# A change to a kernel

A Trainium2 kernel in Tile. Each change is traced through the code before it is run; then its result is given, and at the end why.

## The inputs

From the reference program:

~~~python
kernel_name = 'mk_perceiver_d4_seqx_r4_ac1f24'
~~~

The reference program's inputs, by name, type and shape:

~~~text
x: float32 [16, 64, 256]
ctx_768: float32 [16, 1024, 192]
mask_BxS2_bk0: bool [16, 1024]
L0_xattn_Wq: float32 [256, 256]
L0_xattn_Wk: float32 [256, 192]
L0_xattn_Wv: float32 [256, 192]
L0_xattn_Wo: float32 [256, 256]
L0_attn_ln_w: float32 [256]
L0_attn_ln_b: float32 [256]
L0_attn_in_proj_w: float32 [1288, 256]
L0_attn_conv_w: float32 [768, 4]
L0_attn_conv_b: float32 [768]
L0_attn_dt_bias: float32 [8]
L0_attn_A_log: float32 [8]
L0_attn_D: float32 [8]
L0_attn_norm_w: float32 [512]
L0_attn_out_proj_w: float32 [256, 512]
L0_ffn_gate_w: float32 [8, 256]
L0_ffn_up_w: float32 [8, 256, 256]
L0_ffn_up_b: float32 [8, 256]
L0_ffn_down_w: float32 [8, 256, 256]
L0_ffn_down_b: float32 [8, 256]
L0_ffn_sh_up_w: float32 [256, 256]
L0_ffn_sh_up_b: float32 [256]
L0_ffn_sh_down_w: float32 [256, 256]
L0_ffn_sh_down_b: float32 [256]
L1_xattn_Wq: float32 [256, 512]
L1_xattn_Wk: float32 [192, 512]
L1_xattn_Wv: float32 [192, 512]
L1_xattn_Wo: float32 [512, 256]
L1_xattn_bo: float32 [256]
L1_attn_norm_w: float32 [256]
L1_attn_in_proj_w: float32 [1024, 256]
L1_attn_in_proj_b: float32 [1024]
L1_attn_conv_w: float32 [512, 512, 4]
L1_attn_conv_b: float32 [512]
L1_attn_out_proj_w: float32 [256, 512]
L1_attn_out_proj_b: float32 [256]
L1_attn_A_log: float32 [512, 16]
L1_attn_D_param: float32 [512]
L1_attn_dt: float32 [512]
L1_attn_B_param: float32 [512, 16]
L1_attn_C_param: float32 [512, 16]
L1_ffn_gate_w: float32 [8, 256]
L1_ffn_w1: float32 [8, 256, 1024]
L1_ffn_b1: float32 [8, 1024]
L1_ffn_w2: float32 [8, 1024, 256]
L1_ffn_b2: float32 [8, 256]
L2_xattn_Wq: float32 [256, 512]
L2_xattn_Wk: float32 [192, 512]
L2_xattn_Wv: float32 [192, 512]
L2_xattn_Wo: float32 [512, 256]
L2_xattn_bo: float32 [256]
L2_attn_in_proj_w: float32 [1024, 256]
L2_attn_conv_w: float32 [512, 1, 4]
L2_attn_conv_b: float32 [512]
L2_attn_x_proj_w: float32 [48, 512]
L2_attn_dt_proj_w: float32 [512, 16]
L2_attn_dt_proj_b: float32 [512]
L2_attn_A_log: float32 [512, 16]
L2_attn_D: float32 [512]
L2_attn_norm_w: float32 [512]
L2_attn_out_proj_w: float32 [256, 512]
L2_ffn_gate_w: float32 [8, 256]
L2_ffn_correction_bias: float32 [8]
L2_ffn_Wg: float32 [8, 256, 128]
L2_ffn_Wu: float32 [8, 256, 128]
L2_ffn_Wd: float32 [8, 128, 256]
L2_ffn_Wg_s: float32 [256, 128]
L2_ffn_Wu_s: float32 [256, 128]
L2_ffn_Wd_s: float32 [128, 256]
L3_xattn_ln_x_g: float32 [192]
L3_xattn_ln_x_b: float32 [192]
L3_xattn_ln_l_g: float32 [256]
L3_xattn_ln_l_b: float32 [256]
L3_xattn_qn_g: float32 [64]
L3_xattn_kn_g: float32 [64]
L3_xattn_Wq: float32 [256, 256]
L3_xattn_Wkv: float32 [512, 192]
L3_xattn_Wlkv: float32 [512, 256]
L3_xattn_Wo: float32 [256, 256]
L3_xattn_bo: float32 [256]
L3_attn_Wq: float32 [256, 256]
L3_attn_Wk: float32 [256, 256]
L3_attn_Wv: float32 [256, 256]
L3_attn_Wo: float32 [256, 256]
L3_ffn_wg: float32 [256, 8]
L3_ffn_w1: float32 [8, 256, 1024]
L3_ffn_b1: float32 [8, 1024]
L3_ffn_w2: float32 [8, 1024, 256]
L3_ffn_b2: float32 [8, 256]
~~~

## The kernel

This version passes the check below. Parts that the changes do not touch are left out, as marked.

~~~python
from contextlib import ExitStack
import concourse.bass as bass
import concourse.tile as tile
from concourse import bass_utils, mybir
from concourse._compat import with_exitstack
from concourse.masks import make_identity
F32 = mybir.dt.float32
U8 = mybir.dt.uint8
AF = mybir.ActivationFunctionType
ALU = mybir.AluOpType
AX = mybir.AxisListType
PSUM = bass.MemoryType.PSUM
P = 128
B, TQ, D = 16, 64, 256
N = B * TQ
# ... lines 16 to 21 left out
        self.at, self.n = {}, 0
# ... lines 23 to 55 left out
class Net:
    def __init__(self, ctx, tc, a):
# ... lines 58 to 61 left out
        self.resid = ctx.enter_context(tc.tile_pool(name="resid", bufs=1))
# ... lines 63 to 80 left out
        self.xnT = self.resid.tile([P, 2, N], F32, name="xnT")
# ... lines 82 to 126 left out
    def col(self, name, i=0, n=1, p=P):
        lo, hi = COLS.at[name]
        return self.pcol[:p, lo + i : lo + i + n]
    def cols(self, name):
# ... lines 131 to 157 left out
    def mm(self, out, lhsT, rhs, start=True, stop=True):
        self.in_order(self.nc.tensor.matmul(out, lhsT=lhsT, rhs=rhs, start=start, stop=stop))
# ... lines 160 to 239 left out
    def xattn_direct(self, L):
# ... lines 241 to 248 left out
        with ExitStack() as es:
# ... lines 250 to 302 left out
            def project(b, piece):
# ... lines 304 to 306 left out
                c0, c1 = ctxs[b]
# ... lines 308 to 318 left out
            def projected(b, piece, ps):
                c0, c1 = ctxs[b]
                if piece < 2:
                    ms = slice(piece * P, (piece + 1) * P)
                    for n in range(2):
                        rows = slice(n * 64, (n + 1) * 64)
# ... lines 325 to 329 left out
                for i in range(2):
                    for n in range(2):
                        rows, jj = slice(n * 64, (n + 1) * 64), 2 * jh + i
# ... lines 333 to 354 left out
            def exps(ps, nm):
                pr = thr.tile([P, S], F32, tag="pr", name="pr", bufs=4)
                sm = self.small.tile([P, 1], F32, tag="sm", name="sm", bufs=4)
                act.activation(pr, ps, AF.Exp, bias=nm, accum_out=sm)
# ... lines 359 to 379 left out
            def keep(b):
# ... lines 381 to 383 left out
                act.mul(out, src[:, :, 1, :], side[:, 1:2])
# ... lines 385 to 402 left out
            steps = [(b, c) for b in range(B) for c in range(4)]
# ... lines 404 to 410 left out
            for i, (b, c) in enumerate(steps):
                ahead = steps[i + 1] if i + 1 < len(steps) else None
# ... lines 413 to 455 left out
    def xattn_folded(self, L):
# ... lines 457 to 465 left out
        with ExitStack() as es:
# ... lines 467 to 477 left out
            def norm(g):
                ts = slice(4 * g, 4 * g + 4)
# ... lines 480 to 488 left out
            def norm_T(g):
                for c, copy in enumerate((dve.tensor_copy, act.copy)):
# ... lines 491 to 493 left out
                    copy(self.xnT[:, c, g * 512 : (g + 1) * 512], ps)
            def queries(g, m, ahead=None):
                tok = slice(g * T, (g + 1) * T)
                qT = qTs[g, m] = two.tile([P, T], F32, tag="qT", name="qT", bufs=5)
                ps = bank("psq") if ahead is None else ahead
                for k in range(2):
                    self.mm(ps[:, :T], wq[:, k, m * P : (m + 1) * P], self.xnT[:, k, tok], k == 0, k == 1)
                if ahead is None:
                    dve.tensor_scalar(qT, ps[:, :T], float(DK**-0.5), None, ALU.mult)
                else:
                    act.mul(qT, ps[:, :T], float(DK**-0.5))
            def fold(g, m, other=False, early=False):
# ... lines 506 to 514 left out
                for i in range(2):
                    for hh in range(2):
                        r = slice(hh * DK, (hh + 1) * DK)
# ... lines 518 to 537 left out
            def scores(b, h, between):
                if h == 0:
                    load(b)
                c0, c1 = ctxs[b]
                qw = qws[b // G, h]
                pss = [bank("pss") for _ in range(4)]
                def score(k, u, i, rows, start, stop):
                    for qa in range(4):
                        self.mm(
                            pss[k][qa * 32 : (qa + 1) * 32, u * 256 : (u + 1) * 256],
                            qw[rows, i, b % G, k, u * 32 : (u + 1) * 32],
                            (c0, c1)[i][rows, :, qa, :],
# ... lines 550 to 552 left out
                for k in range(4):
                    for u in range(2):
                        score(k, u, 0, slice(0, P), u == 0, False)
                if between:
                    between()
                for kk in (0, 2):
                    for u in range(2):
                        for k in (kk, kk + 1):
                            score(k, u, 1, slice(k % 2 * 64, k % 2 * 64 + 64), False, u == 1)
# ... lines 562 to 577 left out
            def exps(pss, m):
                prs = [thr.tile([P, 4, 256], F32, tag="pr", name="pr", bufs=4) for _ in range(2)]
                sm = self.small.tile([P, 8], F32, tag="sm", name="sm", bufs=4)
                for i in range(8):
                    act.activation(
# ... lines 583 to 585 left out
                        bias=m[:, i : i + 1],
# ... lines 587 to 593 left out
            def shares(prs, sm, i):
                for k in range(4):
# ... lines 596 to 598 left out
                    else:
                        act.mul(prs[i][:, k, :], prs[i][:, k, :], c)
# ... lines 601 to 605 left out
            def values(b, js, cols=slice(0, 512)):
                if js[0] == 0 and cols.start == 0:
                    outs[b] = [ps_o.tile([P, 512], F32, tag="o0", name="o0"), None]
                for j in js:
                    pT = pTs[b][:, j].rearrange("p q x -> p (q x)")
                    self.mm(outs[b][0][:, cols], cxs[b][:, j, 0:P], pT[:, cols], j == 0, j == NKC - 1)
            def others(b, cols=slice(0, 512)):
                if cols.start == 0:
                    outs[b][1] = ps_o.tile([P, 512], F32, tag="o1", name="o1")
                for j in range(NKC):
                    rows = slice((j % 2) * 64, (j % 2 + 1) * 64)
                    pT = pTs[b][:, j].rearrange("p q x -> p (q x)")
                    self.mm(outs[b][1][rows, cols], cxs[b][:, j, P:C], pT[:, cols], j < 2, j >= NKC - 2)
            def keep(b):
                if b % G2 == 0:
                    ocs[b // G2] = one.tile([P, 2, H, T2], F32, tag="oc", name="oc")
                ts = slice(b % G2 * TQ, (b % G2 + 1) * TQ)
# ... lines 623 to 644 left out
            act.activation(self.small.tile([P, 1], F32, tag="scrap", name="scrap"), self.xnT[:, 1, 0:1], AF.Exp)
# ... lines 646 to 650 left out
            steps = [(b, h) for b in range(B) for h in range(2)]
# ... lines 652 to 658 left out
            for i, (b, h) in enumerate(steps):
                ahead = steps[i + 1] if i + 1 < len(steps) else None
                g, at = (i + 1) // 8, (i + 1) % 8
# ... lines 662 to 695 left out
                if h == 0 and 0 < g < B // G - 1:
                    folded(*fold(g + 1, at // 2))
# ... lines 698 to 717 left out
            for cols in (slice(0, 256), slice(256, 512)):
                values(B - 1, range(NKC), cols)
                others(B - 1, cols)
# ... lines 721 to 724 left out
    def mamba2(self):
        nc, tc, a = self.nc, self.tc, self.a
        dve, act = self.queue("dve", nc.vector), self.queue("act", nc.scalar)
        L = "L0_attn"
        HD, NH, T = 64, 8, TQ
        w_in = a[f"{L}_in_proj_wT"].rearrange("(k p) n -> p k n", p=P)
        wdt = self.w(w_in[:, :, 1280:1288], [P, 2, 8], "wdt")
# ... lines 732 to 734 left out
        halves = [slice(0, 64), slice(64, 128)]
        with ExitStack() as es:
# ... lines 737 to 740 left out
            big = front.enter_context(tc.tile_pool(name=f"{L}big", bufs=3, space=PSUM))
# ... lines 742 to 747 left out
            for c in range(4):
                nc.gpsimd.tensor_scalar(wo[:, c, :], wo[:, c, :], self.col(f"{L}_norm_w", c), None, ALU.mult)
            def half(g):
                for c in range(2):
# ... lines 752 to 754 left out
                    out = self.xnT[:, c, g * 512 : (g + 1) * 512]
                    w, b = self.col(f"{L}_ln_w", c), self.col(f"{L}_ln_b", c)
                    if c == 0:
                        dve.tensor_scalar(out, ps, w, b, ALU.mult, ALU.add)
                    else:
                        act.activation(out, ps, AF.Identity, bias=b, scale=w)
                first_products(g)
            pdt = big.tile([P, N], F32, tag="b", name="pdt")
            ahead = {c: big.tile([P, N], F32, tag="b", name="psx") for c in (4, 5)}
            def steps(g):
                for t in range(4 * g, 4 * g + 4):
                    for k in range(2):
                        self.mm(
                            pdt[:, t * NH : (t + 1) * NH],
                            self.xnT[:, k, t * P : (t + 1) * P],
                            wdt[:, k, :],
                            k == 0,
                            k == 1,
                        )
                        if t % 2 and k:
                            yield
            def first_products(g):
                cols = slice(g * 512, (g + 1) * 512)
                more = steps(g)
                for c in (4, 5):
                    for k in range(2):
                        self.mm(
                            ahead[c][:, cols], wx[:, k, (c) * P : (c + 1) * P], self.xnT[:, k, cols], k == 0, k == 1
# ... lines 783 to 787 left out
            xc = one.tile([P, 6, N], F32, name="xc")
            order = (4, 5, 0, 1, 2, 3)
            pss, accs = {}, {}
            def project(c):
# ... lines 792 to 794 left out
                ps = pss[c] = big.tile([P, N], F32, tag="b", name="psx")
                for n in range(2):
                    for k in range(2):
                        self.mm(
                            ps[:, n * 512 : (n + 1) * 512],
                            wx[:, k, c * P : (c + 1) * P],
                            self.xnT[:, k, n * 512 : (n + 1) * 512],
# ... lines 802 to 804 left out
            def tap(c):
                accs[c] = two.tile([P, B, T], F32, tag="cacc", name="cacc", bufs=4)
                act.mul(
                    accs[c].rearrange("p b t -> p (b t)"), pss[c], self.col(f"{L}_conv_w", 4 * c + 3)
                )
            def taps(c):
                src = pss[c].rearrange("p (b t) -> p b t", t=T)
                for k in (2, 1, 0):
                    d = 3 - k
                    dve.scalar_tensor_tensor(
                        accs[c][:, :, d:],
                        src[:, :, : T - d],
                        self.col(f"{L}_conv_w", 4 * c + k),
                        accs[c][:, :, d:],
# ... lines 819 to 821 left out
            def silu(c):
                act.activation(
                    xc[:, c, :], accs[c].rearrange("p b t -> p (b t)"), AF.Silu, bias=self.col(f"{L}_conv_b", c)
                )
            g1, b1 = self.first_norm(mv)
            def residual(t):
                act.activation(
                    self.X[:, t, :], self.X[:, t, :], AF.Identity, bias=b1[:, t : t + 1], scale=g1[:, t : t + 1]
# ... lines 830 to 843 left out
            def gate(t):
                pz = mids[-1].tile([P, 512], F32, tag="m", name="pz")
                for k in range(2):
                    self.mm(pz, self.xnT[:, k, t * P : (t + 1) * P], wz[:, k, :], k == 0, k == 1)
                act.activation(zs[:, t, :], pz, AF.Silu)
            project(4)
            bias = bc(self.bcast(f"{L}_dt_bias"), 1, NT)
            dve.tensor_tensor(dt, pdt[:, : NT * NH].rearrange("p (t h) -> p t h", h=NH), bias, ALU.add)
# ... lines 852 to 886 left out
            gate(0)
            project(3)
            gate(1)
# ... lines 890 to 892 left out
            gate(2)
            silu(1)
            gate(3)
            taps(3)
            silu(2)
            gate(4)
# ... lines 899 to 903 left out
            mids.append(tile_ps)
            xts, xds, ys, rss = {}, {}, {}, {}
            def scores(t):
                tok = slice(t * P, (t + 1) * P)
# ... lines 908 to 913 left out
                for b, r in enumerate(halves):
                    at = slice(t * P + b * T, t * P + (b + 1) * T)
                    self.mm(pg[r, :], xc[:, 4, at], xc[:, 5, at])
# ... lines 917 to 921 left out
                nc.gpsimd.tensor_tensor(xt, xt, bc(self.bcast(f"{L}_D"), 2, HD), ALU.mult)
# ... lines 923 to 949 left out
            for t in range(NT + 3):
                if t < NT:
                    scores(t)
                if 5 + t < NT:
                    gate(5 + t)
# ... lines 955 to 961 left out
    def conv_taps(self, pool, dve, act):
        nc = self.nc
        L = "L1_attn"
        def par(n):
            return self.cols(f"{L}_{n}")
# ... lines 967 to 1000 left out
    def mamba_conv(self):
        nc, tc, a = self.nc, self.tc, self.a
        dve, act = self.queue("dve", nc.vector), self.queue("act", nc.scalar)
        L = "L1_attn"
# ... lines 1005 to 1009 left out
        with ExitStack() as es:
# ... lines 1011 to 1015 left out
            lo, hi = ROWS.at[f"{L}_out_proj_b"]
# ... lines 1017 to 1026 left out
            gs = one.tile([P, 4, N], F32, name="gs")
            xt = one.tile([P, NT, P], F32, name="xt")
            yt = one.tile([P, NT, P], F32, name="yt")
            o = one.tile([P, 4, N], F32, name="o")
# ... lines 1031 to 1033 left out
            def project(c, n):
                ps = mid.tile([P, 512], F32, tag="m", name="psi")
                cols = slice(n * 512, (n + 1) * 512)
                for k in range(2):
                    self.mm(ps, w_in[:, k, c * P : (c + 1) * P], self.xnT[:, k, cols], k == 0, k == 1)
                    if k == 0:
                        yield
                b = self.col(f"{L}_in_proj_b", c)
                if c < 4:
                    out = xp[:, c, n * HB : (n + 1) * HB, 3:]
                    act.activation(out, ps.rearrange("p (b t) -> p b t", t=TQ), AF.Identity, bias=b)
                else:
                    act.activation(gs[:, c - 4, cols], ps, AF.Silu, bias=b)
# ... lines 1047 to 1054 left out
            def convolved(c, n):
# ... lines 1056 to 1065 left out
                ins = act.activation(
                    xs[c][:, n * HB : (n + 1) * HB], ps.rearrange("p (b t) -> p b t", t=TQ), AF.Silu, bias=self.col(f"{L}_conv_b", c)
                )
                started.append(ins.ins.name)
                yield
            def taps(c, lo, hi):
                x, K = xs[c][:, lo:hi], self.taps[:, c]
                name = f"acc{c}{lo}"
                acc, odd = (one.tile([P, hi - lo, TQ], F32, name=name + n) for n in "eo")
                dve.tensor_scalar(acc, x, K[:, 0:1], None, ALU.mult)
                dve.tensor_scalar(odd[:, :, 1:], x[:, :, : TQ - 1], K[:, 1:2], None, ALU.mult)
                for l in range(2, TQ):
                    y = (acc, odd)[l % 2][:, :, l:]
                    dve.scalar_tensor_tensor(y, x[:, :, : TQ - l], K[:, l : l + 1], y, ALU.mult, ALU.add)
                dve.tensor_tensor(acc[:, :, 1:], acc[:, :, 1:], odd[:, :, 1:], ALU.add)
                return c, slice(lo * TQ, hi * TQ), acc
            def gated(c, cols, acc):
                dve.tensor_tensor(o[:, c, cols], acc.rearrange("p b t -> p (b t)"), gs[:, c, cols], ALU.mult)
# ... lines 1084 to 1090 left out
            def toeplitz(i, more, every):
                T = two.tile([P, TB, TQ], F32, tag="T", name="T", bufs=4)
# ... lines 1093 to 1096 left out
                for d in range(TB):
                    if (i * TB + d) % every == 0:
                        next(more, None)
                    for r in (slice(0, 64), slice(64, 128)):
# ... lines 1101 to 1107 left out
            def rest():
                for i in (5, 6, 7):
                    for h in range(2):
                        yield from project(i, h)
                for t in range(0, NT, 2):
                    part(0, t)
                    part(0, t + 1)
                    yield
                gated(*sums[1])
                for t in range(0, NT, 2):
                    part(1, t)
                    part(1, t + 1)
                    yield
# ... lines 1121 to 1137 left out
            more = rest()
# ... lines 1139 to 1145 left out
            for g in range(2):
# ... lines 1147 to 1149 left out
                cols = slice(g * 512, (g + 1) * 512)
                dve.tensor_tensor(o[:, 3, cols], ps, gs[:, 3, cols], ALU.mult)
            def added(lo, hi):
                X = self.X[:, lo:hi, :]
                at = lo % 2
                nc.vector.tensor_tensor(X, X, pos[lo // 2][:, at : at + hi - lo], ALU.add)
# ... lines 1156 to 1170 left out
    def mamba1(self):
        nc, tc, a = self.nc, self.tc, self.a
        dve, act = self.queue("dve", nc.vector), self.queue("act", nc.scalar)
        L = "L2_attn"
        NS, G, TK, LAG = 16, 2, 512, 3
        NG = NS // G
        w_in = self.w(a[f"{L}_in_proj_wT"].rearrange("(k p) n -> p k n", p=P), [P, 2, 1024], "w_in")
        wx = self.w(a[f"{L}_x_proj_wT"].rearrange("(k p) n -> p k n", p=P), [P, 4, 64], "wx")
        wdt = self.w(a[f"{L}_dt_proj_wT"], [P, 512], "wdt")
        wo = self.w(a[f"{L}_out_proj_wT"].rearrange("(k p) n -> p k n", p=P), [P, 4, D], "wo")
        with ExitStack() as es:
            one = es.enter_context(tc.tile_pool(name=f"{L}one", bufs=1))
            dram = es.enter_context(tc.tile_pool(name=f"{L}dram", bufs=1, space=bass.MemoryType.DRAM))
            d_C = dram.tile([NS, N], F32, name="d_C")
            u = one.tile([P, 4, N], F32, name="u")
            zs = one.tile([P, NT, 512], F32, name="zs")
            duT = one.tile([P, NT, 512], F32, name="duT")
            Bt = one.tile([P, NT, NS], F32, name="Bt")
            dl2, dl3 = (one.tile([P, N], F32, name=n) for n in ("dl2", "dl3"))
            wA = one.tile([P, 4, NS], F32, name="wA")
            dAs = [one.tile([P, G, TK], F32, name=f"dA{i}") for i in range(3)]
            duh = es.enter_context(tc.tile_pool(name=f"{L}duh", bufs=1))
            ps_b = es.enter_context(tc.tile_pool(name=f"{L}ps_b", bufs=4, space=PSUM))
            proj = ExitStack()
            pone = proj.enter_context(tc.tile_pool(name=f"{L}pone", bufs=1))
            two = proj.enter_context(tc.tile_pool(name=f"{L}two", bufs=2))
            big = proj.enter_context(tc.tile_pool(name=f"{L}big", bufs=2, space=PSUM))
            self.norm_T(ps_b, "b")
            self.set_order(True)
            pss, accs = {}, {}
            def project(c):
                ps = pss[c] = big.tile([P, N], F32, tag="b", name="psi")
                for n in range(2):
                    for k in range(2):
                        self.mm(
                            ps[:, n * 512 : (n + 1) * 512],
                            w_in[:, k, c * P : (c + 1) * P],
                            self.xnT[:, k, n * 512 : (n + 1) * 512],
                            k == 0,
                            k == 1,
# ... lines 1211 to 1217 stand in the diff
                    d = 3 - k
                    dve.scalar_tensor_tensor(
                        accs[c][:, :, d:],
                        src[:, :, : TQ - d],
                        self.col(f"{L}_conv_w", 4 * c + k),
                        accs[c][:, :, d:],
                        ALU.mult,
                        ALU.add,
                    )
            def silu(c):
                act.activation(
                    u[:, c, :], accs[c].rearrange("p b t -> p (b t)"), AF.Silu, bias=self.col(f"{L}_conv_b", c)
                )
            def gate(t):
                ps = ps_b.tile([P, 512], F32, tag="b", name="psz")
                for k in range(2):
                    self.mm(ps, self.xnT[:, k, t * P : (t + 1) * P], w_in[:, k, 512:], k == 0, k == 1)
                return t, ps
            def gated_by(t, ps):
                act.activation(zs[:, t, :], ps, AF.Silu)
            xr = pone.tile([P, 512], F32, name="xr")
            def low(c):
                for n in range(2):
                    self.mm(px[n * 64 : (n + 1) * 64, :], wx[:, c, :], u[:, c, n * 512 : (n + 1) * 512], c == 0, c == 3)
            project(0)
            tap(0)
            taps(0)
            project(1)
            tap(1)
            taps(1)
            act.activation(wA.rearrange("p c n -> p (c n)"), self.cols(f"{L}_A_log"), AF.Exp)
            dve.tensor_scalar(wA, wA, -1.0, None, ALU.mult)
            order = mybir.DependencyInfo(mybir.DependencyClass.NoSync, mybir.DependencyReason.DATA)
            for c in range(4):
                ins = nc.gpsimd.tensor_scalar(wo[:, c, :], wo[:, c, :], self.col(f"{L}_norm_w", c), None, ALU.mult)
                tc.add_manual_dep(ins.ins, self.last_root.ins.name, order, reason="after the norm")
# ... lines 1254 to 1259 stand in the diff
            taps(2)
            silu(1)
            project(3)
            tap(3)
            taps(3)
# ... lines 1265 to 1270 stand in the diff
            first = [gate(1)]
            gated_by(*first.pop())
# ... lines 1273 to 1299 stand in the diff
            units = [(hf, g, c) for hf in range(2) for g in range(NG) for c in range(4)]
            def decays(i):
                hf, g, c = units[i]
                src = dls[c][:, hf * TK : (hf + 1) * TK].rearrange("p (b s) -> p b s", s=TQ)[:, :, 1:]
# ... lines 1304 to 1334 stand in the diff
                    t = 4 * hf + j
                    self.tr(pt[:, j * P : (j + 1) * P], dus[c][:, t * P : (t + 1) * P])
                act.copy(duT[:, hf * 4 : hf * 4 + 4, c * P : (c + 1) * P], pt.rearrange("p (t q) -> p t q", q=P))
            for x in zps:
                gated_by(*x)
# ... lines 1340 to 1352 stand in the diff
            proj.close()
            ps_y = es.enter_context(tc.tile_pool(name=f"{L}ps_y", bufs=1, space=PSUM))
            thr = es.enter_context(tc.tile_pool(name=f"{L}thr", bufs=3))
            self.set_order(True)
            dBs, dgs, cbs, hs, rss, sqs = {}, {}, {}, {}, {}, {}
            py = ps_y.tile([P, 4, 512], F32, name="py")
            def inputs(hf, g, c, first=False):
                if c == 0:
                    cb = cbs[hf, g] = thr.tile([P, G, TK], F32, tag="cb", name="cb", bufs=2)
                    nc.sync.dma_start(out=cb, in_=bc(d_C[g * G : (g + 1) * G, hf * TK : (hf + 1) * TK], 0, P))
                    dgs[hf, g] = thr.tile([P, 4, P], F32, tag="dg", name="dg", bufs=3)
                d = dBs[hf, g, c] = thr.tile([P, 512], F32, tag="dB", name="dB", bufs=9)
                t = 4 * hf + c
                if first and c > 1:
                    dve.tensor_scalar(d, duT[:, t, :], Bt[:, t, g * G : g * G + 1], None, ALU.mult)
                else:
                    act.mul(d, duT[:, t, :], Bt[:, t, g * G : g * G + 1])
                act.mul(dgs[hf, g][:, c, :], self.ident, Bt[:, t, g * G + 1 : g * G + 2])
            def scan(i, n):
                hf, g, c = units[i]
                ch = slice(c * P, (c + 1) * P)
                pb = ps_b.tile([P, TK], F32, tag="b", name="pb")
                for t in range(4):
                    at = pb[:, t * P : (t + 1) * P]
                    if n == 0:
                        self.tr(at, dBs[hf, g, t][:, ch])
                    else:
                        self.mm(at, duT[:, 4 * hf + t, ch], dgs[hf, g][:, t, :])
# ... lines 1381 to 1390 left out
            def turn_into(t, ch, x, start, stop):
                self.in_order(
                    nc.tensor.matmul(
                        py[:, t, ch],
                        lhsT=x,
                        rhs=self.ident,
                        start=start,
                        stop=stop,
                        is_transpose=True,
                        skip_group_check=True,
                    )
                )
            def add(i, n):
                hf, g, c = units[i]
                ch = slice(c * P, (c + 1) * P)
                for t in range(4):
                    turn_into(
                        t,
                        ch,
                        hs[i][:, n, t * P : (t + 1) * P],
                        g == 0 and n == 0 and c == 0,
                        g == NG - 1 and n == G - 1 and c == 3,
                    )
# ... lines 1414 to 1420 stand in the diff
                if t == 0:
                    sqs[hf] = self.small.tile([P, 4], F32, tag="sums1", name="sums1")
                    rss[hf] = self.small.tile([P, 4], F32, tag="rs1", name="rs1")
            def square(hf, t):
                y, scrap, sq = zs[:, 4 * hf + t, :], duT[:, 4 * hf + t, :], sqs[hf][:, t : t + 1]
                if hf and t == 3:
                    dve.tensor_tensor_reduce(scrap, y, y, 1.0, 0.0, ALU.mult, ALU.add, sq)
                else:
                    act.activation(scrap, y, AF.Square, accum_out=sq)
            def roots(hf, lo, hi):
                self.rsqrt(rss[hf][:, lo:hi], sqs[hf][:, lo:hi], 1.0 / 512, 1e-8, hi - lo)
            def turned(hf, t):
                pt = ps_b.tile([P, 512], F32, tag="b", name="pty")
                for c in range(4):
                    self.tr(pt[:, c * P : (c + 1) * P], zs[:, 4 * hf + t, c * P : (c + 1) * P])
                at = (4 * hf + t) * P
                act.copy(u[:, :, at : at + P], pt.rearrange("p (c k) -> p c k", c=4))
# ... lines 1438 to 1447 left out
            for i in range(len(units) + LAG):
# ... lines 1449 to 1456 left out
                if i + 2 < len(units):
                    decays(i + 2)
# ... lines 1459 to 1471 left out
                at, late = divmod(i - turn - 1, 4)
                if 0 <= at < 4 and late == 0:
                    turned(0, at)
                if 0 <= at < 4 and late == 2:
                    output(0, at)
# ... lines 1477 to 1501 left out
    def context_weights(self):
        nc, L = self.nc, "L3_xattn"
# ... lines 1504 to 1511 left out
        def finish(pool):
            pb = pool.tile([P, 512], F32, tag="m", name="pbx")
            for k, n in enumerate((P, C1)):
                bk = own.tile([P, P], F32, name=f"bk{k}")
                nc.vector.tensor_scalar(bk, self.ones, self.col(f"{L}_ln_x_b", k), None, ALU.mult)
                self.mm(pb, bk[:n], wx[:n, k, :], k == 0, k == 1)
            nc.scalar.copy(bx, pb)
            for k in range(2):
                nc.vector.tensor_scalar(wx[:, k, :], wx[:, k, :], self.col(f"{L}_ln_x_g", k), None, ALU.mult)
# ... lines 1521 to 1526 left out
    def xattn3(self):
        nc, tc, a = self.nc, self.tc, self.a
        dve, act = self.queue("dve", nc.vector), self.queue("act", nc.scalar)
        L = "L3_xattn"
# ... lines 1531 to 1535 left out
        with ExitStack() as es:
# ... lines 1537 to 1561 left out
            nc.vector.tensor_scalar(
                gain, self.col(f"{L}_qn_g"), self.col(f"{L}_kn_g"), -(64**-0.5), ALU.mult, ALU.mult
            )
            row = one.tile([P, D], F32, name="row")
            lo, hi = ROWS.at[f"{L}_bo"]
            nc.scalar.dma_start(out=row, in_=a["prow"][:, lo:hi].to_broadcast([P, D]))
            qb = one.tile([P, 2, B, TQ], F32, name="qb")
            oT = one.tile([P, 2, N], F32, name="oT")
            kks, vvs = [], []
            for i in range(2):
                for lst, nm in ((kks, "kk"), (vvs, "vv")):
                    x = one.tile([P, KT, H, 64], F32, name=f"{nm}{i}")
                    nc.gpsimd.memset(x[64 - 64 * i : 128 - 64 * i, NKC], 0.0)
                    lst.append(x)
# ... lines 1576 to 1596 left out
            def latents(b):
                own = slice(b % 2 * 64, b % 2 * 64 + 64)
                if b % 2 == 0:
                    pl = mid.tile([P, 512], F32, tag="m", name="pkl")
                    for k in range(2):
                        self.mm(pl, self.xnT[:, k, b * TQ : b * TQ + P], wl[:, k, :], k == 0, k == 1)
# ... lines 1603 to 1609 left out
            def project(b, j):
                c0, c1 = ctxs[b]
                kk, vv = kks[b % 2], vvs[b % 2]
                pp = [mid.tile([P, 512], F32, tag="m", name="pkv") for _ in range(2)]
                for n in range(2):
                    jj = 4 * n + j
                    self.mm(pp[n], c0[:, jj * P : (jj + 1) * P], wx[:, 0, :], True, False)
                for n in range(2):
                    r = slice(n * 64, (n + 1) * 64)
# ... lines 1619 to 1631 left out
            def turn(pt, at, x):
                self.tr(pt[:, at * P : (at + 1) * P], x)
# ... lines 1634 to 1653 left out
            def scores(b, lo, hi):
                pss = [mid.tile([P, 512], F32, tag="m", name="pss") for _ in range(2)]
                for c in range(2):
                    for r in range(2):
                        u, rows = (r ^ c) * 64, slice(r * 64, r * 64 + 64)
                        self.mm(pss[c][u : u + 64, : hi - lo], qb[rows, c, b, :], st["kT"][rows, c, lo:hi])
# ... lines 1660 to 1691 left out
            def norm(g):
# ... lines 1693 to 1695 left out
                ts = slice(4 * g, 4 * g + 4)
# ... lines 1697 to 1702 left out
            def norm_T(g):
                for c in range(2):
# ... lines 1705 to 1707 left out
                    dve.tensor_scalar(
                        self.xnT[:, c, g * 512 : (g + 1) * 512],
                        ps,
                        self.col(f"{L}_ln_l_g", c),
                        self.col(f"{L}_ln_l_b", c),
# ... lines 1713 to 1715 left out
            def queries(i):
                ps = mid.tile([P, 512], F32, tag="m", name="psq")
                for t in range(2):
                    tt = 2 * i + t
                    for k in range(2):
                        self.mm(
                            ps[:, t * D : (t + 1) * D], self.xnT[:, k, tt * P : (tt + 1) * P], wq[:, k, :], k == 0, k == 1
# ... lines 1723 to 1726 left out
            def queries_T(i, q):
# ... lines 1728 to 1731 left out
                act.mul(qb[:, :, 4 * i : 4 * i + 4, :], pt.rearrange("p (c b q) -> p c b q", c=2, b=4), gain)
# ... lines 1733 to 1764 left out
            for b in range(B):
# ... lines 1766 to 1782 left out
                for c in range(2):
                    least(b, psl, S, KEYS, prs, nms, c)
                    least(b, pss, 512, S, prs, nms, c)
                    act.activation(prs[c], prs[c], AF.Exp, bias=nms[c], scale=-1.0, accum_out=sums[:, c : c + 1])
# ... lines 1787 to 1789 left out
                act.mul(prs[0], prs[0], sums[:, 0:1])
# ... lines 1791 to 1795 left out
                act.mul(prs[1], prs[1], sums[:, 1:2])
# ... lines 1797 to 1845 left out
    def attn3(self):
        nc, tc, a = self.nc, self.tc, self.a
        dve, act = self.queue("dve", nc.vector), self.queue("act", nc.scalar)
        L = "L3_attn"
# ... lines 1850 to 1855 left out
        with ExitStack() as es:
# ... lines 1857 to 1865 left out
            for i in range(2):
                aug = one.tile([P, 2 * H, 32], F32, name=f"aug{i}")
                nc.gpsimd.memset(aug, 0.0)
                augs.append(aug)
            for i in range(4):
                v = one.tile([P, H, HD + 1], F32, name=f"v{i}")
                nc.gpsimd.memset(v, 1.0)
                vs.append(v)
# ... lines 1874 to 1881 left out
            def project(t):
                tok = slice(t * P, (t + 1) * P)
                ps = mid.tile([P, 512], F32, tag="m", name="pqk")
                for k in range(2):
                    self.mm(ps, self.xnT[:, k, tok], wqk[:, k], k == 0, k == 1)
                pv = mid.tile([P, 512], F32, tag="m", name="pv")
                for k in range(2):
                    self.mm(pv[:, :D], self.xnT[:, k, tok], wv[:, k, :], k == 0, k == 1)
# ... lines 1890 to 1899 left out
            def channels(t):
                pts = []
                for i in range(2):
# ... lines 1903 to 1906 left out
                    pts.append(pt)
# ... lines 1908 to 1911 left out
            def queries(t):
                qb = st[t]["qb"] = two.tile([P, 4, 2, 4, TQ], F32, tag="qb", name="qb")
                src = st[t].pop("t")[0].rearrange("p c (b q) -> p c b q", q=TQ)
                for h in range(2):
                    act.mul(qb[:, :, :, h, :], src, own[:, h : h + 1])
                for h in range(2, 4):
                    dve.tensor_scalar(qb[:, :, :, h, :], src, own[:, h : h + 1], None, ALU.mult)
            def scores(t):
                qb, ka = st[t].pop("qb"), st[t].pop("ka")
                ps = ps_s.tile([P, 8, 2, TQ], F32, tag="s", name="pss")
                for g in range(8):
                    c, h = divmod(2 * g, 4)
                    for b in range(2):
                        for hh in range(2):
                            r = slice(64 * hh, 64 * hh + 64)
# ... lines 1927 to 1943 left out
            def values(t):
# ... lines 1945 to 1947 left out
                for h in range(H):
                    for b in range(2):
                        r = slice(b * 64, (b + 1) * 64)
# ... lines 1951 to 2005 left out
    def logits(self, ps, wg, ts):
        for t in ts:
            for k in range(2):
                self.mm(ps[:, t * 8 : (t + 1) * 8], self.xnT[:, k, t * P : (t + 1) * P], wg[:, k, :], k == 0, k == 1)
    def wide(self, ps, w, c, n):
        cols = slice(n * 512, (n + 1) * 512)
        for k in range(2):
            self.mm(ps[:, cols], w[:, k, c * P : (c + 1) * P], self.xnT[:, k, cols], k == 0, k == 1)
# ... lines 2014 to 2038 left out
    def add_down_bias(self, comb, i, big, mid, pool, more=None):
        nc = self.nc
        pc = big.tile([P, N], F32, tag="b", name="pc")
# ... lines 2042 to 2044 left out
        cT = pool.tile([9, N], F32, name="combT")
        nc.gpsimd.memset(cT, 1.0)
        nc.vector.tensor_copy(cT[:8], pc[:8, :])
        for t in range(NT):
            tok = slice(t * P, (t + 1) * P)
# ... lines 2050 to 2054 left out
    def experts(self, comb, hidden, act, w_up, w_down, b_up, big, mid, two, between):
        nc = self.nc
        HC = hidden // P
        for e in range(8):
            wu, wd = w_up(e), w_down(e)
            hT = two.tile([P, HC, N], F32, tag="hT", name="hT")
            for c in range(HC):
                ps = big.tile([P, N], F32, tag="b", name="pu")
                for n in range(2):
                    for k in range(2):
                        self.mm(
                            ps[:, n * 512 : (n + 1) * 512],
                            wu[:, k, c * P : (c + 1) * P],
                            self.xnT[:, k, n * 512 : (n + 1) * 512],
# ... lines 2069 to 2071 left out
                nc.scalar.activation(hT[:, c, :], ps, act, bias=self.col(b_up, e * HC + c))
# ... lines 2073 to 2081 left out
    def moe_pools(self, es, L, tiles=2):
        tc = self.tc
        return (
            es.enter_context(tc.tile_pool(name=f"{L}one", bufs=1)),
            es.enter_context(tc.tile_pool(name=f"{L}two", bufs=2)),
            es.enter_context(tc.tile_pool(name=f"{L}big", bufs=tiles, space=PSUM)),
            es.enter_context(tc.tile_pool(name=f"{L}mid", bufs=4, space=PSUM)),
        )
    def choose(self, wg, d_x, one, mid):
        nc = self.nc
        J = 2 * NT
# ... lines 2093 to 2097 left out
        gate = one.tile([P, 2, NT], F32, name="gate")
# ... lines 2099 to 2102 left out
        def logits(g):
            for t in range(4 * g, 4 * g + 4):
                for k in range(2):
                    nc.tensor.matmul(
                        pg[:, t * 8 : (t + 1) * 8],
                        lhsT=self.xnT[:, k, t * P : (t + 1) * P],
# ... lines 2109 to 2138 left out
        dve.tensor_reduce(gate, prod, AX.X, ALU.add)
        return p, oh, pq[:, :P].rearrange("p (e j) -> p e j", e=8), upto, prod, gate
    def over_both(self, p, gate, eps, one):
        dve = self.queue("dve", self.nc.vector)
        z = one.tile([P, 2, NT], F32, name="z")
        dve.tensor_tensor(z[:, 0], gate[:, 0], gate[:, 1], ALU.add)
# ... lines 2145 to 2158 left out
    def slots(self, place, oh, r, gate, comb, val, i, NG, one, big, mid, taken):
# ... lines 2160 to 2166 left out
        at = one.tile([P, J, NG + 1], F32, name="at")
# ... lines 2168 to 2170 left out
        dve.tensor_tensor(at, bc(sl, 2, NG + 1), bc(self.nth[:, : NG + 1], 1, J), ALU.is_gt)
        dve.tensor_reduce(low, at[:, :, 1:], AX.X, ALU.add)
        dve.scalar_tensor_tensor(low, low, -float(P), sl, ALU.mult, ALU.add)
        pool.tensor_tensor(at[:, :, :NG], at[:, :, :NG], at[:, :, 1:], ALU.subtract)
        spot = self.spot.rearrange("p k t -> p (k t)")
        pool.tensor_tensor(val[:, 0, :, :NG], at[:, :, :NG], bc(spot, 2, NG), ALU.mult)
# ... lines 2177 to 2186 left out
        for h in range(4):
            js = slice(h * J // 4, (h + 1) * J // 4)
# ... lines 2189 to 2191 left out
        rows = one.tile([P, 3, P], F32, name="rows")
        dve.tensor_copy(rows[:, 0], pi[:, :P])
        pf = mid.tile([P, 512], F32, tag="m", name="pf")
        self.mm(pf[:, :32], rows[:, 0], self.fold)
        src, to = (one.tile([P, NG], I32, name=f"at{k}") for k in range(2))
        dve.tensor_copy(src, pf[:, :NG])
        got = taken(src)
        pool.tensor_tensor(gate, gate, bc(r, 1, 2), ALU.mult)
        pool.tensor_tensor(val[:, 1, :, :NG], at[:, :, :NG], bc(gate.rearrange("p k t -> p (k t)"), 2, NG), ALU.mult)
        pool.tensor_tensor(val[:, 2, :, :NG], at[:, :, :NG], bc(self.token, 2, NG), ALU.mult)
        pb = [big.tile([P, 2, D], F32, tag="b", name="pb") for _ in range(4)]
        for k in range(2):
            for q in range(4):
                rg = slice(32 * q, 32 * q + 9)
# ... lines 2206 to 2209 left out
        act.copy(rows[:, 1:], pw)
        for k in range(2):
            self.mm(pf[:, 32 + 32 * k : 64 + 32 * k], rows[:, 1 + k], self.fold)
# ... lines 2213 to 2232 left out
    def expert(self, xg, n, wu, wd, bias, act, weight, to, g, d_y, sent, big, mid, two, full=1):
# ... lines 2234 to 2243 left out
        for c in range(HC):
            if c % (2 * per) == 0:
                pus = [big.tile([P, per, W], F32, tag="b", name="pu") for _ in range(2)]
# ... lines 2247 to 2249 left out
            nc.scalar.activation(hT[:, c, :], ps, act, bias=bias[:, c : c + 1])
        y = two.tile([P, full, D], F32, tag="y", name="y")
        po = mid.tile([P, 512], F32, tag="m", name="pd")
        for i in range(n):
# ... lines 2254 to 2260 left out
            ins = nc.gpsimd.indirect_dma_start(
# ... lines 2262 to 2265 left out
                bounds_check=2 * N - 1,
# ... lines 2267 to 2270 left out
            sent.append(ins.ins.name)
        return y
    def numbers(self, one):
        row = one.tile([P, N], F32, name="numbers")
        self.nc.gpsimd.iota(row, [[1, N]], base=0, channel_multiplier=0, allow_small_or_imprecise_dtypes=True)
# ... lines 2276 to 2280 left out
    def add_sent(self, d_y, sent, last, src, g, row, one, pool, mid):
# ... lines 2282 to 2288 left out
        for t in range(NT):
            yk = pool.tile([P, 2, D], F32, tag="yk", name="yk", bufs=NT)
            ins = nc.sync.dma_start(out=yk, in_=d_y.rearrange("(k t p) d -> t p k d", t=NT, p=P)[t])
            for other in sent:
                self.tc.add_manual_dep(ins.ins, other, sync, reason="sent rows")
# ... lines 2294 to 2305 left out
    def ffn0(self):
        nc, a = self.nc, self.a
        L = "L0_ffn"
# ... lines 2309 to 2311 left out
        with ExitStack() as es:
            one, two, big, mid = self.moe_pools(es, L)
# ... lines 2314 to 2347 left out
    def ffn1(self):
        nc, tc, a = self.nc, self.tc, self.a
        L = "L1_ffn"
        NG = 2 * N // P + 7
        I32 = mybir.dt.int32
        wg = self.w(a[f"{L}_gate_wT"].rearrange("(k p) n -> p k n", p=P), [P, 2, 8], "wg")
        with ExitStack() as es:
            one, two, big, mid = self.moe_pools(es, L, 4)
# ... lines 2356 to 2361 left out
            p, oh, pq, seen, prod, gate = self.choose(wg, d_x, one, mid)
# ... lines 2363 to 2386 left out
            rows, ups, downs, xTs, hTs, pus, pds, ys = ({} for _ in range(8))
# ... lines 2388 to 2476 left out
        a, L = self.a, "L2_ffn"
# ... lines 2478 to 2482 left out
    def ffn2(self):
        nc, a = self.nc, self.a
        L = "L2_ffn"
        NG, I = 4, P
        wg = self.w(a[f"{L}_gate_wT"].rearrange("(k p) n -> p k n", p=P), [P, 2, 8], "wg")
        with ExitStack() as es:
            finish = self.context_weights()
            one, two, big, mid = self.moe_pools(es, L)
# ... lines 2491 to 2540 left out
    def ffn3(self):
        nc, a = self.nc, self.a
        L = "L3_ffn"
        CAP = 2 * N // 8
        wg = self.w(a[f"{L}_wg"].rearrange("(k p) n -> p k n", p=P), [P, 2, 8], "wg")
        with ExitStack() as es:
            one, two, big, mid = self.moe_pools(es, L, 4)
# ... lines 2548 to 2556 left out
            p, oh, pq, _, prod, gate = self.choose(wg, d_x, one, mid)
# ... lines 2558 to 2571 left out
            for e in range(8):
# ... lines 2573 to 2576 left out
                bias = self.col(f"{L}_b1", e * 8, 8)
                rest = wu, wd, bias, AF.Relu, weight, to
# ... lines 2579 to 2603 left out
    L = "L0_xattn"
# ... lines 2605 to 2608 left out
    for L in ("L1_xattn", "L2_xattn"):
# ... lines 2610 to 2613 left out
    L = "L0_attn"
    d[f"{L}_in_proj_wT"] = i[f"{L}_in_proj_w"].T
    d[f"{L}_out_proj_wT"] = i[f"{L}_out_proj_w"].T
    L = "L1_attn"
# ... lines 2618 to 2620 left out
    L = "L2_attn"
# ... lines 2622 to 2704 left out
~~~

## The check

Each version is built for the chip and then run in the instruction-level simulator with its race detector on. The run must end, and the outputs must be finite and agree with the reference within bounds. A version can fail by a data race, a semaphore race, a deadlock, NaN or inf, wrong values, a read of memory that it has not written, or a refusal by the build. The simulator fills memory that was never written with NaN and refuses most reads of bytes that still belong to an earlier tile. Tile gives a tile its slot at its first write; tiles of one tag take their slots in the order in which the code first writes them, while other ready work may be reordered; a deadlock over slots is found when the kernel is built. The race detector takes semaphore waits and drains, with what follows from them, as order. Queue order serves between TensorE's matmuls and transposes, except in the row-tile case below; on another engine it does not order a compute instruction's write after an earlier compute instruction's read, whatever the distance. It also counts as data races, when nothing orders them, two engines on one PSUM bank and 32-partition quadrant, reads included; two matmuls from different row tiles of one tiling mode into one bank and quadrant; and two Pool instructions in which different Q7 cores both read or both write the same 16 partitions, the cores being counted from each operand's start partition. A wait on an engine's compute instruction covers its earlier compute instructions. Most reads of SBUF or PSUM bytes last written under another tensor's name are refused, padding included.

## Change 1, to the kernel above

~~~diff
--- before.py
+++ after.py
@@ -1211,7 +1211,10 @@
                         )
             def tap(c):
                 accs[c] = two.tile([P, B, TQ], F32, tag="cacc", name="cacc")
-                act.mul(accs[c].rearrange("p b t -> p (b t)"), pss[c], self.col(f"{L}_conv_w", 4 * c + 3))
+                acc = accs[c].rearrange("p b t -> p (b t)")
+                for n in range(2):
+                    cols = slice(n * 512, (n + 1) * 512)
+                    act.mul(acc[:, cols], pss[c][:, cols], self.col(f"{L}_conv_w", 4 * c + 3))
             def taps(c):
                 src = pss[c].rearrange("p (b t) -> p b t", t=TQ)
                 for k in (2, 1, 0):
@@ -1254,6 +1257,10 @@
             for dA in dAs:
                 ins = nc.gpsimd.memset(dA, 0.0)
                 tc.add_manual_dep(ins.ins, self.last_root.ins.name, order, reason="after the norm")
+            dus = [u[:, c, :] for c in range(4)]
+            skips = [duh.tile([P, N], F32, name=f"skip{c}") for c in (0, 1)] + [self.xnT[:, k, :] for k in (0, 1)]
+            def skip(c):
+                act.mul(skips[c], u[:, c, :], self.col(f"{L}_D", c))
             silu(0)
             project(2)
             tap(2)
@@ -1265,6 +1272,7 @@
             first = [gate(0)]
             silu(2)
             gated_by(*first.pop())
+            skip(0)
             px = ps_b.tile([P, 512], F32, tag="b", name="px")
             low(0)
             low(1)
@@ -1273,27 +1281,28 @@
             low(2)
             silu(3)
             low(3)
+            skip(1)
             dve.tensor_copy(xr, px)
             for n in range(2):
                 nc.sync.dma_start(out=d_C[:, n * 512 : (n + 1) * 512], in_=xr[64 * n + 48 : 64 * n + 64, :])
             xn = self.xn.rearrange("p t d -> p (t d)")
             dls = [xn[:, :N], xn[:, N:], dl2, dl3]
             es_, ws = (pone.tile([P, 4, N], F32, name=n) for n in ("es", "ws"))
-            def steps(c0):
-                for c in (c0, c0 + 1):
-                    pss[c] = big.tile([P, N], F32, tag="b", name="psd")
+            def step(c):
+                pss[c] = big.tile([P, N], F32, tag="b", name="psd")
                 for n in range(2):
-                    for c in (c0, c0 + 1):
-                        r = 64 * n + 32 * (c % 2)
-                        rows = slice(r, r + NS)
-                        self.mm(pss[c][:, n * 512 : (n + 1) * 512], wdt[rows, c * P : (c + 1) * P], xr[rows, :])
+                    r = 64 * n + 32 * (c % 2)
+                    rows = slice(r, r + NS)
+                    self.mm(pss[c][:, n * 512 : (n + 1) * 512], wdt[rows, c * P : (c + 1) * P], xr[rows, :])
             def exp(c):
                 bias = self.col(f"{L}_dt_proj_b", c)
                 act.activation(es_[:, c], pss[c], AF.Abs, bias=bias)
+                if c > 1:
+                    act.activation(dls[c], pss[c], AF.Relu, bias=bias)
                 act.activation(es_[:, c], es_[:, c], AF.Exp, scale=-1.0)
+            def positive(c):
+                dve.tensor_scalar(dls[c], pss[c], self.col(f"{L}_dt_proj_b", c), 0.0, ALU.add, ALU.max)
             def rest(c):
-                bias = self.col(f"{L}_dt_proj_b", c)
-                dve.tensor_scalar(dls[c], pss[c], bias, 0.0, ALU.add, ALU.max)
                 dve.tensor_scalar(ws[:, c], es_[:, c], 1.0, None, ALU.add)
                 dve.scalar_tensor_tensor(es_[:, c], ws[:, c], 1.0, es_[:, c], ALU.subtract, ALU.subtract)
                 dve.tensor_tensor(dls[c], dls[c], es_[:, c], ALU.subtract)
@@ -1304,31 +1313,33 @@
                 for n in range(G):
                     out = dAs[i % 3][:, n, :].rearrange("p (b s) -> p b s", s=TQ)[:, :, 1:]
                     act.activation(out, src, AF.Exp, scale=wA[:, c, g * G + n : g * G + n + 1])
-            steps(0)
+            for c in (0, 1):
+                step(c)
             pB = ps_b.tile([P, 4, P], F32, tag="b", name="pB")
             for j in range(4):
                 self.tr(pB[:, j, :], xr[:, j * P : (j + 1) * P])
+            zps = [gate(2)]
             exp(0)
+            positive(0)
+            exp(1)
+            positive(1)
+            for c in (2, 3):
+                step(c)
+            zps += [gate(3), gate(4)]
+            exp(2)
+            exp(3)
             rest(0)
-            exp(1)
             dve.tensor_copy(
                 Bt.rearrange("p (h j) n -> p j h n", h=2), pB.rearrange("p j (h x) -> p j h x", h=2)[:, :, :, NS : 2 * NS]
             )
-            rest(1)
-            zps = [gate(2), gate(3)]
-            steps(2)
-            zps += [gate(4), gate(5)]
-            exp(2)
-            rest(2)
-            exp(3)
-            rest(3)
+            zps.append(gate(5))
+            for c in (1, 2, 3):
+                rest(c)
             for c in range(4):
                 act.activation(ws[:, c], ws[:, c], AF.Ln)
-            dus = [self.xnT[:, 0, :], self.xnT[:, 1, :]] + [duh.tile([P, N], F32, name=f"du{c}") for c in (2, 3)]
             def product(c):
                 dve.tensor_tensor(dls[c], dls[c], ws[:, c], ALU.add)
                 dve.tensor_tensor(dus[c], dls[c], u[:, c, :], ALU.mult)
-                nc.gpsimd.tensor_scalar(u[:, c, :], u[:, c, :], self.col(f"{L}_D", c), None, ALU.mult)
             def by_tokens(hf, c):
                 pt = ps_b.tile([P, 512], F32, tag="b", name="ptd")
                 for j in range(4):
@@ -1340,13 +1351,15 @@
             for t in (6, 7):
                 gated_by(*gate(t))
             product(0)
+            product(1)
             by_tokens(0, 0)
             decays(0)
-            product(1)
             by_tokens(0, 1)
+            skip(2)
             product(2)
+            decays(1)
             by_tokens(0, 2)
-            decays(1)
+            skip(3)
             product(3)
             by_tokens(0, 3)
             self.set_order(False)
@@ -1414,7 +1427,7 @@
                 if g == 1 + c and n == 0:
                     for t in range(4):
                         at = (4 * hf + t) * P
-                        turn_into(t, ch, u[:, c, at : at + P], False, False)
+                        turn_into(t, ch, skips[c][:, at : at + P], False, False)
             def gated(hf, t):
                 y = zs[:, 4 * hf + t, :]
                 dve.tensor_tensor(y, py[:, t, :], y, ALU.mult)
~~~

### Trace

1. Hunks in order.
- H1, `tap`: one `act.mul` over `pss[c]` becomes two, one per 512-column PSUM bank, into tag `cacc`.
- H2: `dus` now aliases `u[:, c, :]`. `skips` is two new `duh` tiles `skip0`, `skip1` plus `xnT[:, 0]`, `xnT[:, 1]`. `skip(c)` writes `u*D` on ScalarE.
- H3: `skip(0)` goes after gate 0's silu.
- H4: `skip(1)` goes after `low(3)`. `steps` becomes `step(c)`. The relu moves to `positive` (DVE, c = 0, 1) or into `exp` (ACT, c = 2, 3).
- H5: new order of `step`, `gate`, `exp`, `positive`, `rest` and the `Bt` copy; tags `big/b` and `ps_b/b`. The old `dus` and the GpSimd `u*D` are removed.
- H6: `product`, `decays` and `skip(2)`, `skip(3)` are reordered.
- H7: `turn_into` reads `skips[c]` in place of `u`.

2. H1. `acc` is [128, 1024] and the halves 0:512 and 512:1024 cover it. `taps(c)` reads both banks of `pss[c]` on DVE and read-modify-writes `accs[c][:, :, d:]` over all 16 batches. That depends on both muls, so ACT and DVE never meet on one bank. The first mul may overlap the n = 1 matmuls, which write the other bank.

3. Are the `skips` written before they are read, from unmodified `u`?
- `skip(0)` follows `silu(0)` and `skip(1)` follows `silu(1)`; both read raw `u`.
- `product(c)` overwrites `u[:, c]` in place with `dls*u`. `skip(0)` and `skip(1)` come long before `product(0)` and `product(1)`. `skip(2)` directly precedes `product(2)`, and `skip(3)` precedes `product(3)`. Each is an ACT read followed by a DVE write of the same bytes of one tile, a tracked write-after-read.
- `low(c)` reads `u` before any product.
- The in-place `tensor_tensor` has output equal to its second input exactly, with no partial overlap, and both inputs start at partition 0.
- `by_tokens` then transposes `dus[c] = u[:, c]`, which holds delta·u as before.
The values are the same as in the old version.

4. Does `skip(2)` or `skip(3)` overwrite `xnT` too early? The last readers of `xnT` in this layer are `gate(6)` and `gate(7)`, traced before `product(0)`. Both skips come later. The bytes keep the name `xnT`, and the old code wrote them at the same stage as `dus[0]`, `dus[1]`. The new point is that they now live until `turn_into` reads them at `g == 1 + c`. The printed lines of that phase write `u` (`turned`), `zs`, `duT`, `py` and the pool tiles, never `xnT`. `output` is left out (lines 1438 to 1447), as are lines 1477 to 1501.

5. Does `turned(0, at)` clobber something still needed in `u`? It writes `u[:, :, at:at+P]` for tokens 0 to 511. The calls `by_tokens(1, c)` read tokens 512 to 1023 of `dus`, now `u`. Their place is not printed, but they must precede the `inputs` of half 1, and `turned(1, ...)` follows all of half 1. The regions and the order do not clash.

6. Space. `du2`, `du3` (4 KiB each per partition) become `skip0`, `skip1` of the same size. The pool `duh` is opened before `pone` with the same total, so growth is nil even though first writes come earlier.

7. Row tiles in `step`. `r = 64n + 32(c%2)`: c = 0 gives rows 0 and 64, c = 1 gives 32 and 96. For one c, n = 0 writes bank 0 of `pss[c]` and n = 1 writes bank 1. Each bank receives one matmul with start and stop set. Different c are different live tiles. Slot reuse waits on the ACT and DVE readers, which waited on the previous matmul. No two row tiles share a bank.

8. Slots of `big/b` (2). Writes run psi2, psi3, psd0, psd1, psd2, psd3.
- psd0 and psd1 need the psi tiles freed by `tap` and `taps`, traced earlier.
- psd2 needs psd0 freed by `exp(0)` Abs and `positive(0)`. psd3 needs `exp(1)` and `positive(1)`. All four are traced before `step(2)` and depend only on steps 0 and 1.
- `exp(2)` and `exp(3)` free theirs on ACT alone.
No cycle exists here.

9. Slots of `ps_b/b` (4), with PE, ACT and DVE in traced order. By `low(3)` gates 0 and 1 are consumed and `px` is live.
- `px` is freed by `dve.tensor_copy(xr, px)`.
- `pB` takes slot count 1, gate 2 makes 2, gate 3 makes 3, gate 4 makes 4.
- Gate 5 needs a fifth slot, so `pB` must be freed by the `Bt` copy.
- The copy sits on DVE after `rest(0)`, which needs `es_[:, 0]` from `exp(0)` and `dls[0]` from `positive(0)`. None of these needs gate 5, which is last on PE at that point. The copy runs and gate 5 gets the slot.
- Gates 2 to 5 are freed by `gated_by(*x)` on ACT after the four `Ln`. These need `rest(1..3)`, which need `exp(2)` and `exp(3)`, which need steps 2 and 3, ahead of gate 5 on PE.
- Gates 6 and 7 and the `ptd` tiles follow.
The chain always advances, so the build finds no deadlock.

10. Two engines on one PSUM bank? For c = 0, 1, ACT Abs reads `pss[c]` and DVE `positive(c)` reads the same banks. The Trainium skill, page "PSUM — Partial Sum Buffer", states that even two readers on one bank and quadrant collide. No data edge joins them: `positive(0)` writes `dls[0]` and does not touch `es_`. The order comes from Tile's bank tracking, which serializes accesses of two engines to the same bank within one tensor, and both reads are of the tile `psd`. For c = 2, 3 both readers are on ACT.

11. Values of `dls`. `Relu(ps + bias)` on ACT equals `max(ps + bias, 0)` on DVE, with PSUM source, SBUF output and a [128, 1] bias, all legal. `dl2` and `dl3` are first written by the Relu, before `rest(2)` and `rest(3)` read them. `dls[0]` and `dls[1]` are written by `positive` before `rest`. Each c gets exactly one relu. `rest(0)` to `rest(3)` all precede the `Ln` loop.

12. `decays`. Unit 0 has c = 0 and unit 1 has c = 1. `decays(0)` follows `product(0)` and `decays(1)` follows `product(1)`, so `dls` is complete. The loop continues at `decays(i + 2)`.

13. ACT neighbours of the new instructions. `skip(0)` sits between gate 0's silu and the next silu; `skip(1)` follows `silu(3)`; `skip(2)` and `skip(3)` follow `duT` copies. Their outputs are disjoint from the neighbours' operands. The removed GpSimd multiply carried the edges from `product` to `turn_into`; the ACT write of `skips[c]` now gives a tracked read-after-write to the PE read.

14. Weighing. No certain fault was found: slots resolve, every read has a prior write, and values match. The riskiest new access is `positive(c)` reading `pss[c]` next to the ACT Abs, closed by the bank serialization within the tile `psd`. Next is `xnT` holding the skip terms through the scan, closed by the absence of a writer in the printed scan lines and by `gate(7)` preceding `skip(2)`. The forecast is a pass.

Verdict before the run: it passes the check (chance of passing: 85 in 100).

### Result

The version passed the check. It also gave the right result on a Trainium2 chip.

## Why change 1 passed

A near version read memory that it had not written, or went out of bounds:

~~~text
RuntimeError: Attempt to read data for sbuf tensor ws_19545 (id: 1564) accessed memory that's potentially conflicting with
  - pT_18960 (line 537, id: 1514)
  - pr_19052 (line 579, id: 1518)
~~~

From that version to this one:

~~~diff
--- before.py
+++ after.py
@@ -1334,5 +1334,5 @@
             )
             zps.append(gate(5))
-            for c in (1, 2):
+            for c in (1, 2, 3):
                 rest(c)
             for c in range(4):
@@ -1347,5 +1347,4 @@
                     self.tr(pt[:, j * P : (j + 1) * P], dus[c][:, t * P : (t + 1) * P])
                 act.copy(duT[:, hf * 4 : hf * 4 + 4, c * P : (c + 1) * P], pt.rearrange("p (t q) -> p t q", q=P))
-            rest(3)
             for x in zps:
                 gated_by(*x)
~~~

The place that could most easily break is the order of `rest(c)` and the `Ln` loop. `ws` is first written, one slice `ws[:, c]` of 1024 columns at a time, in `rest(c)` by `dve.tensor_scalar(ws[:, c], es_[:, c], 1.0, None, ALU.add)`. The loop `for c in range(4): act.activation(ws[:, c], ws[:, c], AF.Ln)` then reads all four slices. Tile draws its edges from the traced order, so each `rest(c)` must be traced before that loop. `rest(0)` is called ahead of the `Bt` copy, and `for c in (1, 2, 3): rest(c)` covers the other three slices.

The near version ran `for c in (1, 2)` and called `rest(3)` only after the `Ln` loop, just before `for x in zps`. The `Ln` for c = 3 then read `ws[:, 3]` with no earlier write under that name. The message names the tensor, `ws_19545`, and the earlier owners of the bytes, `pT_18960` and `pr_19052`. It does not name the instruction, but of the printed reads of `ws` in that version only the `Ln` on `ws[:, 3]` has no earlier write. The rule comes from the check and the message: most reads of SBUF or PSUM bytes last written under another tensor's name are refused, this one among them. By the code, `rest(3)` would also overwrite that `Ln` result, so `product(3)` would add `ws[:, 3]` without the logarithm (not run).

The trace in hindsight. The forecast was right. Step 11 decided it: "`rest(0)` to `rest(3)` all precede the `Ln` loop", though it did not name `ws` as the tile at stake, and step 14 ranked other accesses as riskier. Steps 4 and 5 rested on left-out lines: `output`, the calls `by_tokens(1, c)` and the tail of the scan. Step 10 rested on Tile's bank tracking, not on a printed line. The pass settles these for this version: the race detector reported no bank conflict between `positive(c)` and the `Abs`, and the correct outputs, on the chip too, show no early overwrite of `xnT` or `u`.

To carry over. When a change reorders per-chunk helper calls, list for each chunk index the call that first writes its slice, and check that it is traced before any loop that reads all the chunks, as `rest(3)` before the `Ln` loop over `ws`.
